# A change to a kernel

A Trainium2 kernel in raw Bass. Each change is traced through the code before it is run; then its result is given, and at the end why.

## The inputs

From the reference program:

~~~python
kernel_name = 'mk_gnn_preln_d4_gnn_r32_31e075'
~~~

The reference program's inputs, by name, type and shape:

~~~text
x: float32 [3125, 128]
src: int32 [50000]
dst: int32 [50000]
L0_gnn_W_lin: float32 [128, 128]
L0_gnn_W_agg: float32 [128, 128]
L1_gnn_W_l1: float32 [256, 128]
L1_gnn_b_l1: float32 [256]
L1_gnn_W_r1: float32 [256, 128]
L1_gnn_W_l2: float32 [256, 256]
L1_gnn_b_l2: float32 [256]
L1_gnn_W_r2: float32 [256, 256]
L1_gnn_res1_W: float32 [256, 128]
L1_gnn_res1_b: float32 [256]
L1_gnn_res2_W: float32 [256, 128]
L1_gnn_res2_b: float32 [256]
L1_gnn_fc1_W: float32 [256, 256]
L1_gnn_fc1_b: float32 [256]
L1_gnn_fc2_W: float32 [256, 256]
L1_gnn_fc2_b: float32 [256]
L1_gnn_fc3_W: float32 [128, 256]
L1_gnn_fc3_b: float32 [128]
L2_gnn_W_self: float32 [128, 128]
L2_gnn_b_self: float32 [128]
L2_gnn_W_nei: float32 [128, 128]
L2_gnn_b_nei: float32 [128]
L3_gnn_W: float32 [128, 128]
L3_gnn_W_self: float32 [128, 128]
L3_gnn_a_in: float32 [4, 64]
L3_gnn_a_out: float32 [4, 64]
L3_gnn_bias: float32 [128]
L3_gnn_ln_gamma: float32 [128]
L3_gnn_ln_beta: float32 [128]
~~~

## The kernel

This version passes the check below. Parts that the changes do not touch are left out, as marked.

~~~python
from contextlib import ExitStack
import numpy as np
import concourse.bass as bass
from concourse import mybir
F32 = mybir.dt.float32
F16 = mybir.dt.float16
BF16 = mybir.dt.bfloat16
I32 = mybir.dt.int32
ALU = mybir.AluOpType
ACT = mybir.ActivationFunctionType
AX_X = mybir.AxisListType.X
P = 128
N_NODES, N_EDGES, D = 3125, 50000, 128
TILES = -(-N_NODES // P)
NP_ = TILES * P
# ... lines 16 to 18 left out
GROUP = 8
SLOTS = 2 * GROUP
LAP = 4
BANDS = 2
BW = NP_ // BANDS
BQ = 4
# ... lines 25 to 29 left out
CH = tuple(chunk_bound(b) for b in BUCKETS)
CHUNKS = max(CH)
ST = tuple(c // SLOTS for c in CH)
GR = tuple(c // GROUP for c in CH)
LP = tuple(c // (GROUP * LAP) for c in CH)
SB = (0, ST[0])
GB = (0, GR[0])
# ... lines 37 to 39 left out
RING = 3
HALVES = 2 * RING
BLK = 400
NBLK = NP_ // BLK
HEADS, HD = 4, 32
H1 = 256
SC = 4 * HEADS
SPLIT = 3
ROW_ATT = D + SPLIT * HEADS
RING1 = 3
NEG_BIG = -float(2.0 ** 100)
BANK = 512
DEG_COL = NP_
LAST = BUCKETS[0] - 1
C_ID, C_TRI, C_TRII, C_IOTA, C_ONE, C_PID = 0, 128, 256, 384, 384 + CHUNKS, 384 + CHUNKS + 128
C_PICK = C_PID + 1
C_ALL = C_PICK + HEADS * P
BASE = 8
SIGNS = SPLIT * HEADS + 2 * BASE + BASE // 2
# ... lines 59 to 61 left out
W_AT = {}
# ... lines 63 to 67 left out
BCOL = {"b_l1": 0, "b_l2": 2, "res1": 4, "res2": 6, "fc1": 8, "fc2": 10}
# ... lines 69 to 78 left out
def gnn_kernel(nc, edges, x_in, consts, steps, weights, bias_cols, bias_rows, attn, out):
    with ExitStack() as ctx:
        def sb(name, shape, dt=F32):
            return ctx.enter_context(nc.sbuf_tensor(name, shape, dt))
        def sem(name):
            return ctx.enter_context(nc.semaphore(name))
        def dram(name, shape, dt=F32):
            return nc.dram_tensor(name, shape, dt, kind="Internal").ap()
        PS = ctx.enter_context(nc.psum_tensor("PS", [P, 8 * BANK], F32))
        cst = sb("cst", [P, C_ALL])
        ident, tri, tri_incl = cst[:, C_ID:C_ID + P], cst[:, C_TRI:C_TRI + P], cst[:, C_TRII:C_TRII + P]
        iota = cst[:, C_IOTA:C_IOTA + CHUNKS]
        ones = cst[:, C_ONE:C_ONE + P]
        pid = cst[:, C_PID:C_PID + 1]
        ident_b = sb("ident_b", [P, P], BF16)
# ... lines 94 to 99 stand in the diff
        brow = sb("brow", [P, ROWS, D])
        rowsum = sb("rowsum", [P, D])
        attn_sb = sb("attn_sb", [P, SC])
        Wx = sb("Wx", [P, SC])
        x = sb("x", [P, TILES, D])
        h = sb("h", [P, TILES, D])
        rdeg = sb("rdeg", [P, NP_])
        st = sb("st", [P, 8, TILES])
        parts = sb("parts", [P, 2, TILES, SPLIT * HEADS])
        src_deg = sb("src_deg", [P, TILES])
        part_h = sb("part_h", [P, TILES * HEADS], BF16)
        rden = sb("rden", [P, 2, TILES * HEADS])
        idx = sb("idx", [P, 2, CHUNKS], I32)
        key = sb("key", [P, 2, CHUNKS])
        tile_off = sb("tile_off", [1, 2, CHUNKS], I32)
        chunk_tile = sb("chunk_tile", [P, 2, CHUNKS], F16)
        tile_sel = sb("tile_sel", [TILES, 2, CHUNKS])
        cnt = sb("cnt", [P, 6, CELLS])
        cnt_i = sb("cnt_i", [P, 2, CELLS], I32)
        col = sb("col", [CELLS, 4])
        col_i = sb("col_i", [CELLS, 2], I32)
        score_buf = sb("score_buf", [P, 2, GROUP, SIGNS], BF16)
        exs = sb("exs", [P, 2, GROUP, SPLIT * HEADS], BF16)
        U0 = 4
        ACT_COLS = 3
        arena = sb("arena", [P, 29600])
        def view(at, width, rows=P):
            return arena[0:rows, at:at + width]
        hT = view(12800, NP_)
        h1T = view(0, 2 * NP_).rearrange("p (c n) -> p c n", c=2)
        agg2T = view(2 * NP_, 2 * NP_).rearrange("p (c n) -> p c n", c=2)
        aggT = view(16000, NP_)
        scr = aggT.rearrange("p (t f) -> p t f", t=TILES)
        rest = view(0, NP_).rearrange("p (t f) -> p t f", t=TILES)
        spread = view(NP_, NP_).rearrange("p (t n) -> p t n", t=TILES)
        dst_sum = rdeg[:, :]
        def three(a):
            return [a[:, s * NP_ // 2:(s + 1) * NP_ // 2].bitcast(BF16).rearrange("p (t f) -> p t f", t=TILES)
                    for s in range(SPLIT)]
        h_flat = h[:, :, :].rearrange("p t f -> p (t f)")
        narrow = three(view(16000, SPLIT * NP_ // 2))
        wide = (three(view(19200, SPLIT * NP_ // 2)),
                [a.bitcast(BF16).rearrange("p (t f) -> p t f", t=TILES)
                 for a in (h_flat[:, 0:NP_ // 2], h_flat[:, NP_ // 2:NP_], view(16000, NP_ // 2))])
        rest2 = view(2 * NP_, 2 * NP_).rearrange("p (c n) -> p c n", c=2)
        strips = [view(24000 + s * NP_ // 2, NP_ // 2).bitcast(F16) for s in range(RING)]
        halves = [view(24000 + s * BW // 2, BW // 2).bitcast(F16) for s in range(HALVES)]
        place_at = ((0, 5000, 10000, 20800, 22000, 22200, 22648), (0, 10000, 20000, 21600, 22800, 24800, 25248))
        steps_h = view(26400, BW // 2).bitcast(F16)
# ... lines 149 to 154 left out
        A0 = [view(g * U0 * CHUNKS // 2, U0 * CHUNKS // 2, EP).bitcast(F16).rearrange("p (j c) -> p j c", j=U0)
              for g in range(4)]
        B0 = view(3584, 16 * P, EP).bitcast(F16).rearrange("p (g j k c) -> p g j k c", g=4, j=U0, k=2)
        eq0 = view(5632, 8 * P, EP).bitcast(F16).rearrange("p (g j c) -> p g j c", g=4, j=U0)
        dst_in = view(6656, CH[1])
        RING_D, RING_A = GROUP, 4
        QW = BW // BQ
        src_quarter, dst_low, hi_i = view(0, CH[1]), view(CH[1], CH[1]), view(2 * CH[1], CH[1])
        oh_d = [view(7200 + s * QW // 2, QW // 2).bitcast(F16) for s in range(RING_D)]
        oh_s = [view(8800 + s * BQ * P // 2, BQ * P // 2).bitcast(F16) for s in range(RING_D)]
        stage = [view(11424 + s * BW // 2, BW // 2).bitcast(F16) for s in range(RING_A)]
        blk = view(20800, 8 * BLK).rearrange("p (x o c n) -> p x o c n", x=2, o=2, c=2)
        EDGE = [HEADS * c for c in CH]
# ... lines 168 to 172 left out
        rT = view(27488, 2 * HEADS * P, TILES).rearrange("p (d h e) -> p d h e", d=2, h=HEADS)
# ... lines 174 to 177 left out
        def heads(at, d):
            return big[:, at * EDGE[d]:(at + 1) * EDGE[d]].rearrange("p (h k) -> p h k", h=HEADS)
        def pairs(at, d):
            return big[:, at * EDGE[d]:(at + 2) * EDGE[d]].rearrange("p (q k) -> p q k", q=2 * HEADS)
        mrb = [big[:, 0:3 * e].bitcast(BF16).rearrange("p (s q k) -> p s q k", s=SPLIT, q=2 * HEADS) for e in EDGE]
        cmax = [heads(3, d) for d in range(2)]
        mr = [pairs(4, d) for d in range(2)]
# ... lines 185 to 187 left out
               for e in EDGE]
        ex = [heads(8, d) for d in range(2)]
        sender = [view(16128, e).rearrange("p (h k) -> p h k", h=HEADS) for e in EDGE]
        reset = [view(16128 + e, e // 2).rearrange("p (a k) -> p a k", a=2) for e in EDGE]
# ... lines 192 to 202 stand in the diff
        ohT = G_flat[:, 0:LAP * GROUP * P // 2].bitcast(BF16).rearrange("p (g j e) -> p g j e", g=LAP, j=GROUP)
        A = dram("A", [NP_, NP_], F16)
        order0 = dram("order0", [P * CH[0], 1], I32)
        T_att = [dram(f"T_att{d}", [NP_, ROW_ATT]) for d in range(2)]
# ... lines 207 to 226 left out
        strip_here = [sem(f"strip_here{s}") for s in range(RING)]
# ... lines 228 to 232 left out
        table = {n: sem(f"table_{n}") for n in ("att0", "att1")}
        digits_ready = sem("digits_ready")
        centred, squared, senders_summed = sem("centred"), sem("squared"), sem("senders_summed")
        round_done = sem("round_done")
# ... lines 237 to 244 left out
        fc3_summed, z_ready, log_ready = sem("fc3_summed"), sem("z_ready"), sem("log_ready")
        out2_summed = sem("out2_summed")
        wx_summed, wx_ready = sem("wx_summed"), sem("wx_ready")
        proj_summed, proj_ready = sem("proj_summed"), sem("proj_ready")
# ... lines 249 to 257 stand in the diff
        oh_again, turned, ohT_ready = sem("oh_again"), sem("turned"), sem("ohT_ready")
        er_summed, er_ready = sem("er_summed"), sem("er_ready")
        arg_ready, ex_ready, exb_ready = sem("arg_ready"), sem("ex_ready"), sem("exb_ready")
        ex_here = sem("ex_here")
# ... lines 262 to 265 left out
        dve_link = linker(nc.vector, dve_step)
# ... lines 267 to 272 left out
        def place_views(d):
            m, s, pr, ev, cl, cm, ed = place_at[d]
            c = BUCKETS[d]
            return (view(m, c * EC // 2, EP).bitcast(F16), view(s, c * EC // 2, EP).bitcast(F16),
                    view(pr, PROD * EC, EP).rearrange("p (a b) -> p a b", a=PROD),
                    view(ev, 3 * EC, EP).bitcast(I32).rearrange("p (a b) -> p a b", a=3),
                    view(cl, EC // 2, EP).bitcast(F16), view(cm, CH[d], c),
                    view(ed, 2 * EC, EP).bitcast(I32).rearrange("p (a b) -> p a b", a=2))
        def place_dve(v, d):
# ... lines 282 to 286 left out
            if d == 0:
                dve_link(v.tensor_scalar(ev_i[:, 0, :], dst_i, 7, None, ALU.arith_shift_right))
                dve_link(v.tensor_copy(cell_h, ev_i[:, 0, :]))
            else:
                v.tensor_scalar(ev_i[:, 0, :], src_i, 7, None, ALU.arith_shift_right)
                dve_link(v.tensor_scalar(ev_i[:, 1, :], dst_i, float(BW), None, ALU.is_ge))
                dve_link(v.scalar_tensor_tensor(cell_h, ev_i[:, 0, :], float(BANDS), ev_i[:, 1, :], ALU.mult, ALU.add))
# ... lines 294 to 301 left out
            v.tensor_tensor(n, end, before, ALU.subtract).then_inc(counts_ready, 1)
# ... lines 303 to 305 left out
            dve_link(v.tensor_scalar(k_i, n_i, 7, None, ALU.arith_shift_right))
            dve_link(v.tensor_copy(chunks, k_i))
            dve_link(v.tensor_tensor(before, PS[0:EP, EARLIER:EARLIER + c], before, ALU.subtract))
            dve_link(v.tensor_scalar(col_i[0:c, 0:1], PS[0:c, TOTAL:TOTAL + 1], float(P - 1), float(P), ALU.add, ALU.max))
            dve_link(v.tensor_scalar(col_i[0:c, 1:2], col_i[0:c, 0:1], 7, None, ALU.arith_shift_right))
# ... lines 311 to 315 left out
            dve_link(v.tensor_tensor(first, upto, chunks, ALU.subtract))
            dve_link(v.tensor_scalar(first, first, float(P), -1.0, ALU.mult, ALU.add))
# ... lines 318 to 336 left out
            for t in range(c):
                if done + t >= PROD:
                    v.wait_ge(prod_used, done + t - PROD + 1)
                v.scalar_tensor_tensor(prod[:, t % PROD, :], s3[:, t, :], first[:, t:t + 1], m3[:, t, :],
                                       ALU.add, ALU.mult).then_inc(prod_ready, 1)
# ... lines 342 to 365 left out
        def place_counts_pe(t, d):
# ... lines 367 to 371 left out
            t.matmul(PS[0:c, TOTAL:TOTAL + 1], n, ones[0:EP, 0:1], start=True, stop=True).then_inc(counts_summed, 1)
# ... lines 373 to 420 left out
        def permute_pe(t):
            for k in (4, 5):
                clear_bank(t, k)
            with t.Fori(0, LAPS0) as i:
                for g in range(4):
                    t.wait_ge(payload_ready, 4 * i + g + 1)
                    for j in range(U0):
                        for k in range(2):
                            at = (4 + k) * BANK
# ... lines 430 to 478 left out
        def build_act(a):
            a.sem_inc(slot_free, BANDS)
            a.wait_ge(sorted_ready, 1)
            for c in range(CELLS):
# ... lines 483 to 489 left out
                a.copy(out_, s).then_inc(cell_out, 1)
                a.wait_ge(cell_out, c + 1)
                a.activation(s, s, ACT.Copy, scale=0.0).then_inc(slot_free, 1)
        HT_BLOCKS = -(-TILES // 4)
        def count_pool(p):
            p.wait_ge(lo_ready, 1)
            for c in range(CELLS):
                at = dst_sum[:, c % BANDS * BW:(c % BANDS + 1) * BW]
                p.wait_ge(cell_out, c + 1)
                if c < BANDS:
                    p.tensor_copy(at, stage[c % RING_A]).then_inc(cell_counted, 1)
                else:
                    p.wait_ge(cell_counted, c - BANDS + 1)
                    p.tensor_tensor(at, at, stage[c % RING_A], ALU.add).then_inc(cell_counted, 1)
# ... lines 504 to 521 left out
        def build_sp(sp):
            for c in range(CELLS):
                k, b = c // BANDS, c % BANDS
                sp.wait_ge(cell_out, c + 1)
                sp.dma_start(A[k * P:(k + 1) * P, b * BW:(b + 1) * BW], stage[c % RING_A]).then_inc(a_written[c % RING_A], 16)
            for s in range(RING_A):
                sp.wait_ge(a_written[s], 16 * len(range(s, CELLS, RING_A)))
        def strips_sp(sp, n):
            for k in range(TILES):
                g = n * TILES + k
                if g >= RING:
                    sp.wait_ge(strip_used, g - RING + 1)
                    if TILES <= g - RING < 2 * TILES:
                        sp.wait_ge(strip_counted, g - RING - TILES + 1)
                c = slice(k * P, (k + 1) * P)
                if n < 2:
                    sp.dma_start(strips[g % RING], A[c, :]).then_inc(strip_here[g % RING], 16)
                else:
                    sp.dma_start_transpose(strips[g % RING].unsqueeze(1), A[:, c]).then_inc(strip_here[g % RING], 16)
# ... lines 541 to 549 left out
        def dense_pe(t, n, ready, aside):
            for k in range(TILES):
                g = n * TILES + k
                ready(k)
                t.wait_ge(strip_here[g % RING], 16 * (g // RING + 1))
                for s in range(SPLIT):
                    for a0 in range(0, NP_, BANK):
                        a1 = min(a0 + BANK, NP_)
# ... lines 558 to 571 left out
        def ht_act(a, n):
            for m in range(HT_BLOCKS):
                w = ht_width(m)
                a.wait_ge(hT_summed, HT_BLOCKS * n + m + 1)
                a.copy(hT[:, m * BANK:m * BANK + w], PS[:, SORT:SORT + w]).then_inc(hT_ready, 1)
# ... lines 577 to 579 left out
        def split_act(a, n):
            a.wait_ge(h_ready, n + 1)
            done = SPLIT_FROM[n]
            def hi(g):
                c0, c1 = SPLITS[g]
                a.copy(narrow[0][:, c0:c1, :], h[:, c0:c1, :]).then_inc(hi_ready, 1)
            def mid(g):
                c0, c1 = SPLITS[g]
                a.wait_ge(mid_rest, done + g + 1)
                a.copy(narrow[1][:, c0:c1, :], rest[:, c0:c1, :]).then_inc(mid_ready, 1)
# ... lines 590 to 619 left out
        def count_src_dve(v):
            for k in range(TILES):
                g = TILES + k
                v.wait_ge(strip_here[g % RING], 16 * (g // RING + 1))
                v.tensor_reduce(src_deg[:, k:k + 1], strips[g % RING], AX_X, ALU.add).then_inc(strip_counted, 1)
# ... lines 625 to 643 left out
        def means_dve(v, n):
            v.wait_ge(strip_used, (n + 1) * TILES)
            v.tensor_tensor(aggT, PS[:, 0:NP_], rdeg[:, :], ALU.mult).then_inc(agg_ready, 1)
        def h1_turn_pe(t):
            for n in range(TURNS):
# ... lines 649 to 653 left out
                for k in range(4 * m, min(4 * m + 4, TILES)):
                    at = bank * BANK + (k - 4 * m) * P
# ... lines 656 to 665 left out
        def h1_split_act(a):
            def hi(n):
                bank, _, p = h1_of(n)
                a.wait_ge(h1_turned, n + 1)
                a.copy(p[0], bank).then_inc(hi_ready, 1)
            def mid(n):
                _, left, p = h1_of(n)
                a.wait_ge(mid_rest, H1_MID + n + 1)
                a.copy(p[1], left).then_inc(mid_ready, 1)
# ... lines 675 to 679 left out
        def h1_split_dve(v):
            def mid(n):
                bank, left, p = h1_of(n)
                v.wait_ge(hi_ready, H1_HI + n + 1)
                v.tensor_tensor(left, bank, p[0], ALU.subtract).then_inc(mid_rest, 1)
            def lo(n):
                _, left, p = h1_of(n)
                v.wait_ge(mid_ready, H1_MID + n + 1)
                v.tensor_tensor(p[2], left, p[1], ALU.subtract).then_inc(lo_ready, 1)
# ... lines 689 to 694 left out
        def wide_pe(t):
            t.wait_ge(lo_ready, H1_LO + TURNS)
            w = BW // BQ
            for n in range(BANDS * TILES):
                b, k = n // TILES, n % TILES
                t.wait_ge(half_here[n % HALVES], 16 * (n // HALVES + 1))
                for c in range(2):
                    if b and k == 0:
                        t.wait_ge(agg_ready, 2 + c + 1)
                    for s in range(SPLIT):
                        for q in range(BQ):
                            at = (c * BQ + q) * BANK
# ... lines 707 to 711 left out
        def wide_dve(v):
            for b in range(BANDS):
                v.wait_ge(half_used, (b + 1) * TILES)
                for c in range(2):
                    n = slice(b * BW, (b + 1) * BW)
                    w = BW // BQ
                    v.tensor_tensor(agg2T[:, c, n].rearrange("p (q n) -> p q n", q=BQ), slot(c),
                                    rdeg[:, n].rearrange("p (q n) -> p q n", q=BQ), ALU.mult).then_inc(agg_ready, 1)
# ... lines 720 to 722 left out
        def norm_dve(v, n, relu):
# ... lines 724 to 726 left out
            for t in PARTS_T:
                v.tensor_tensor(h[:, t, :], src[:, t, :], bc(st[:, 0, t], D), ALU.subtract).then_inc(centred, 1)
# ... lines 729 to 756 left out
        def first_split(p):
# ... lines 758 to 761 left out
            p.tensor_tensor(narrow[2], left, narrow[1], ALU.subtract).then_inc(lo_ready, 1)
        def norm_act(a, n):
# ... lines 764 to 767 left out
            a.activation(st[:, 2, :], st[:, 1, :], ACT.Sqrt, bias=eps[:, 0:1], scale=1.0 / D).then_inc(std_ready, 1)
# ... lines 769 to 778 left out
        def wt(name, c=0, width=P):
            at = W_AT[name] + c
            return W[:, at:at + width]
        def lin_pe(t, bank, terms, sem_=None):
# ... lines 783 to 788 left out
        def elu_act(a, n, X, bname):
            a.wait_ge(lin_ready, n)
            for ob in range(2):
                last = a.activation(blk[:, X, 0, ob, :], PS[:, (2 * X + ob) * BANK:(2 * X + ob) * BANK + BLK], ACT.Exp,
                                    bias=bcol[:, BCOL[bname] + ob:BCOL[bname] + ob + 1])
            last.then_inc(exp_ready, 1)
        def elu_dve(v, n, X, bname, dest, res=None):
# ... lines 796 to 807 left out
            for ob in range(2):
                at = (4 + 2 * X + ob) * BANK
                c = BCOL[res[0]] + ob
                last = v.scalar_tensor_tensor(dest[:, ob, :], PS[:, at:at + BLK], bcol[:, c:c + 1], e[:, ob, :],
# ... lines 812 to 816 left out
        def sage1_pe(t):
            with t.Fori(0, PAIRS) as i:
                for X in range(2):
                    t.wait_ge(act_done, 2 * i + 1 + X)
                    lin_pe(t, 2 * X, [("l1", 0, aggT[:, cols(i, X)]), ("r1", 0, hT[:, cols(i, X)])], lin_ready)
        def chain_pe(t):
            with t.Fori(0, PAIRS) as i:
                for X in range(2):
                    c = cols(i, X)
                    t.wait_ge(act_done, 10 + 6 * i - 1 + X)
                    lin_pe(t, 4 + 2 * X, [("res1", 0, hT[:, c])])
# ... lines 828 to 832 left out
                for X in range(2):
                    t.wait_ge(act_done, 10 + 6 * i + 3 + X)
                    lin_pe(t, 4 + 2 * X, [("res2", 0, hT[:, cols(i, X)])])
# ... lines 836 to 840 left out
        def chain_act(a):
            with a.Fori(0, PAIRS) as i:
                for n, name in enumerate(("b_l2", "fc1", "fc2")):
# ... lines 844 to 849 left out
        def chain_dve(v):
            with v.Fori(0, PAIRS) as i:
                for X in range(2):
                    elu_dve(v, 8 + 6 * i + X + 1, X, "b_l2", blk[:, X, 1, :, :], ("res1", 4 * i + X + 1))
                for X in range(2):
# ... lines 855 to 860 stand in the diff
            def bring(i, half):
                n = GB[d] + 2 * i + half
                a.wait_ge(scores_here, n + 1)
                a.wait_ge(sT_summed, n + 1)
                a.copy(score_buf[:, half, :, 0:SPLIT * HEADS], sE[d][:, bass.ds(i * SLOTS + half * GROUP, GROUP), :]) \
                    .then_inc(scores_brought, 1)
            def take(i, half):
                a.wait_ge(sT_summed, 2 + GB[d] + 2 * i + half + 1)
                bank = PS[0:SIGNS, (4 + 2 * half) * BANK:(5 + 2 * half) * BANK].bitcast(BF16)
                a.copy(sT[0:SIGNS, half * GROUP:(half + 1) * GROUP, :],
                       bank.rearrange("p (j e) -> p j e", j=GROUP)).then_inc(sT_ready, 1)
            bring(0, 0)
            with a.Fori(0, ST[d] - 1) as i:
                bring(i, 1)
                take(i, 0)
                bring(i + 1, 0)
                take(i, 1)
            bring(ST[d] - 1, 1)
            take(ST[d] - 1, 0)
            take(ST[d] - 1, 1)
        def top_pe(t, d):
            def turn(i, half):
                at = (4 + 2 * half) * BANK
                t.wait_ge(scores_brought, GB[d] + 2 * i + half + 1)
                t.wait_ge(digits_ready, 2 * (GB[d] + 2 * i + half) + 2)
                bank = PS[0:SIGNS, at:at + BANK].bitcast(BF16)
                for j in range(GROUP):
                    last = t.transpose(bank[:, j * P:(j + 1) * P], score_buf[:, half, j, :], ident_b[:, :])
                last.then_inc(sT_summed, 1)
            def mask(i, half):
                n = 2 * (SB[d] + i) + half
                t.wait_ge(sT_ready, n + 1)
                for q in range(UNITS):
                    s = half * GROUP + q // 2 * QUAD
                    t.wait_ge(reduced, n * UNITS + q + 1)
                    for hd in range(q % 2 * 2, q % 2 * 2 + 2):
                        last = t.matmul(PS[:, hd * BANK:(hd + 1) * BANK], pick[:, hd, :],
                                        sT[:, s:s + QUAD, :].rearrange("p j e -> p (j e)"), start=True, stop=True)
                    last.then_inc(masked_ready, 1)
            turn(0, 0)
            with t.Fori(0, ST[d] - 1) as i:
                turn(i, 1)
                mask(i, 0)
                turn(i + 1, 0)
                mask(i, 1)
            turn(ST[d] - 1, 1)
            mask(ST[d] - 1, 0)
            mask(ST[d] - 1, 1)
            t.wait_ge(masked_ready, UNITS * (GB[d] + GR[d]))
            t.drain().then_inc(round_done, 1)
        def top_dve(v, d):
            def digits(i, half):
# ... lines 913 to 922 stand in the diff
                for q in units:
                    v.wait_ge(masked_ready, (2 * (SB[d] + i) + half) * UNITS + q + 1)
                    u = q % 2 * 2
                    v.tensor_reduce(cmax[d][:, u:u + 2, bass.ds(i * SLOTS + half * GROUP + q // 2 * QUAD, QUAD)],
                                    PS[:, u * BANK:(u + 2) * BANK].rearrange("p (h k e) -> p h k e", h=2, k=QUAD),
                                    AX_X, ALU.max).then_inc(reduced, 1)
            first, second = range(0, UNITS // 2), range(UNITS // 2, UNITS)
            digits(0, 0)
            digits(0, 1)
            with v.Fori(0, ST[d] - 1) as i:
                for half in range(2):
                    reduce(i, half, first)
                    digits(i + 1, half)
# ... lines 936 to 942 stand in the diff
            v.tensor_tensor(reset[d][:, 0, 1:CH[d]], ct[:, 1:CH[d]], ct[:, 0:CH[d] - 1], ALU.not_equal)
            dve_link(v.tensor_tensor(reset[d][:, 1, 0:CH[d] - 1], ct[:, 1:CH[d]], ct[:, 0:CH[d] - 1], ALU.not_equal))
            dve_link(v.tensor_scalar(reset[d], reset[d], NEG_BIG, None, ALU.mult))
            for hd in range(HEADS):
                v.tensor_tensor_scan(mr[d][:, hd, :], reset[d][:, 0, :], cmax[d][:, hd, :], NEG_BIG, ALU.add, ALU.max)
                last = v.tensor_tensor_scan(mr[d][:, HEADS + hd, ::-1], reset[d][:, 1, ::-1], cmax[d][:, hd, ::-1], NEG_BIG,
# ... lines 949 to 964 stand in the diff
                    dve_link(v.tensor_tensor(mr[d], mr[d], mrb[d][:, k, :, :], ALU.subtract))
            v.nop().then_inc(mrb_ready, 1)
            n0 = GB[d]
            def one_hot(i, b):
# ... lines 969 to 971 left out
                v.tensor_tensor(eq[:, b % LAP, :, :], steps_at.unsqueeze(1).to_broadcast([P, GROUP, P]),
                                key[:, d, c].unsqueeze(2).to_broadcast([P, GROUP, P]), ALU.is_equal) \
                    .then_inc(oh_again, 1)
            def take(i, b):
# ... lines 976 to 978 left out
                at = (4 + b % 2) * BANK
                v.tensor_reduce(er[d][:, :, c].rearrange("p q k -> p k q"),
                                PS[:, at:at + 24 * GROUP].rearrange("p (k s q) -> p k q s", s=SPLIT, q=8), AX_X,
# ... lines 982 to 987 left out
                    take(i, b)
            for b in range(LAP):
                if b + AHEAD_OH < LAP:
# ... lines 991 to 1006 stand in the diff
                n = n0 + LAP * i + b
                t.wait_ge(oh_again, n + 1)
                t.wait_ge(ohT_ready, n + 1)
# ... lines 1010 to 1013 left out
            def take(i, b):
# ... lines 1015 to 1017 left out
                for j in range(GROUP):
                    at = (4 + b % 2) * BANK + 24 * j
                    k = bass.ds((i * LAP + b) * GROUP + j, 1)
                    last = t.matmul(PS[:, at:at + 24].rearrange("p (s q) -> p s q", s=SPLIT), ohT[:, b, j, :],
# ... lines 1022 to 1033 left out
        def guard_act(a, d):
            with a.Fori(0, LP[d]) as i:
                for b in range(LAP):
                    n = GB[d] + LAP * i + b
# ... lines 1038 to 1040 left out
                    a.copy(ohT[:, b, :, :], bank.rearrange("p (j e) -> p j e", j=GROUP)).then_inc(ohT_ready, 1)
            a.wait_ge(arg_ready, d + 1)
            a.activation(ex[d], ex[d], ACT.Exp).then_inc(ex_ready, 1)
        ALL_GROUPS = sum(GR)
        FLYING = 4
        PER = GROUP // FLYING
        def stream_pool(p):
            def gather(n):
                d, b = int(n >= GR[0]), n % RING1
                if n == 0:
                    p.wait_ge(order0_ready, 1)
                    for name in ("att0", "att1"):
                        p.wait_ge(table[name], 32)
                if n >= RING1:
                    p.wait_ge(spilled1[b], 16 * (n // RING1))
                    p.wait_ge(scores_here, n - RING1 + 1)
                for j in range(GROUP):
                    k = (n - GB[d]) * GROUP + j
# ... lines 1059 to 1066 left out
            def keep(n):
# ... lines 1068 to 1071 left out
                p.tensor_copy(sE[d][:, g:g + GROUP, :], ring1[:, b, :, D:]).then_inc(scores_here, 1)
# ... lines 1073 to 1085 left out
        def weighted_dve(v, d):
# ... lines 1087 to 1094 left out
            with v.Fori(0, LP[d]) as i:
                v.wait_ge(scaled_ready, GB[d] + RING2 * i + 1)
# ... lines 1097 to 1099 left out
                for b in range(RING2):
# ... lines 1101 to 1110 left out
                    v.tensor_tensor(g, g, ex_at[:, b * GROUP:(b + 1) * GROUP, :].unsqueeze(3)
                                    .to_broadcast([P, GROUP, HEADS, HD]), ALU.mult).then_inc(scaled_ready, 1)
        def weighted_act(a, d):
            for b in range(RING1):
                a.wait_ge(spilled1[b], 16 * len(range(b, GB[d] + GR[d], RING1)))
            def bring(i, b):
                a.wait_ge(weighed, GB[d] + RING2 * i + b + 1)
                c = bass.ds((GB[d] + i * RING2 + b) * (GROUP * ROW_ATT), GROUP * ROW_ATT)
                a.dma_start(ring2[:, b, :, :].rearrange("p j f -> p (j f)"), spill[:, c]).then_inc(back[b], 16)
            def cast(i, b):
                a.wait_ge(oh_third, GB[d] + RING2 * i + b + 1)
# ... lines 1122 to 1124 left out
                a.copy(OHw[:, half, :, :], OH[:, half * GROUP:(half + 1) * GROUP, :]).then_inc(oh_cast, 1)
# ... lines 1126 to 1135 left out
        def weighted_pe(t, d):
            clear_psum(t)
            with t.Fori(0, LP[d]) as i:
                for b in range(RING2):
# ... lines 1140 to 1147 left out
                    for j in range(GROUP):
                        at = bass.ds(tiles[j] * (SPLIT * HEADS) + DEG_COL, SPLIT * HEADS)
                        last = add_to(t, PS[:, at], OHw[:, b % 2, j, :], exs[:, b % 2, j, :])
                    last.then_inc(weighed, 1)
            t.wait_ge(weighed, RING2 + GB[d] + GR[d])
            t.drain().then_inc(weighted_done, 1)
        def weighted_out_dve(v, d):
# ... lines 1155 to 1162 left out
            dve_link(v.tensor_tensor(hv, PS[:, 0:NP_].rearrange("p (n f) -> p n f", f=HD),
                                     rden[:, 1, :].unsqueeze(2).to_broadcast([P, n, HD]), ALU.mult))
# ... lines 1165 to 1167 left out
        def _(sp):
# ... lines 1169 to 1176 left out
            sp.dma_start(W[:, :], weights).then_inc(loaded_w, 16)
            sp.dma_start(bcol[:, :], bias_cols).then_inc(loaded_b, 16)
            sp.dma_start(brow[:, :, :], bias_rows.unsqueeze(0).to_broadcast([P, ROWS, D])).then_inc(loaded_b, 16)
# ... lines 1180 to 1185 left out
            sp.wait_ge(half_used, BANDS * TILES)
# ... lines 1187 to 1192 left out
            for d in range(2):
                rows = T_att[d].rearrange("(t p) f -> p t f", p=P)
                sp.dma_start(rows[:, :, 0:D], h[:, :, :]).then_inc(table[f"att{d}"], 16)
                sp.dma_start(rows[:, :, D:], parts[:, d, :, :]).then_inc(table[f"att{d}"], 16)
# ... lines 1197 to 1199 left out
                .then_inc(stored, 16)
            sp.dma_start(out[(TILES - 1) * P:N_NODES, :], x[0:TAIL, TILES - 1, :]).then_inc(stored, 16)
            sp.wait_ge(stored, 32)
        @block.gpsimd
# ... lines 1204 to 1209 stand in the diff
            p.dma_start(order0.rearrange("(p k) o -> p (k o)", p=P), pads).then_inc(pads_written, 16)
            p.wait_ge(loaded_x, 16 * TILES)
            first_norm(p)
            p.wait_ge(placed, 1)
# ... lines 1214 to 1226 left out
        def _(v):
# ... lines 1228 to 1239 left out
            dve_link(v.tensor_copy(ident_b[:, :], ident))
# ... lines 1241 to 1244 left out
            dve_link(v.tensor_scalar(idx[:, 1, :], idx[:, 1, :], BANDS - 1, None, ALU.bitwise_and))
            dve_link(v.scalar_tensor_tensor(idx[:, 1, :], idx[:, 1, :], float(BW), dst_in, ALU.mult, ALU.add))
            def row(a):
                return a.unsqueeze(1).to_broadcast([P, TILES, D])
            ps3 = PS[:, 0:NP_].rearrange("p (t f) -> p t f", t=TILES)
# ... lines 1250 to 1261 left out
            dve_link(v.tensor_tensor(h[:, :, :], ps3, bc(st[:, 6, :], D), ALU.mult))
# ... lines 1263 to 1278 left out
            split_dve(v, 2)
            spread_src_dve(v)
            means_dve(v, 2)
            v.wait_ge(out2_summed, 1)
# ... lines 1283 to 1288 stand in the diff
            dve_link(v.tensor_copy(score[:, :, :], PS[:, 7 * BANK:7 * BANK + TILES * SC]
                                   .rearrange("p (t c) -> p t c", t=TILES)))
            for d in range(2):
                left = score[:, :, 8 * d:8 * d + HEADS]
                kept = rden[:, 0, :].rearrange("p (t h) -> p t h", h=HEADS)
                ph = part_h[:, :].rearrange("p (t h) -> p t h", h=HEADS)
                for k in range(SPLIT):
# ... lines 1296 to 1298 left out
                    if k < SPLIT - 1:
                        dve_link(v.tensor_tensor(kept, left, part, ALU.subtract))
# ... lines 1301 to 1307 left out
            v.wait_ge(order0_here, 16)
            k0 = idx[:, 0, 0:CH[0]]
            dve_link(v.tensor_scalar(k0, back_i, 255, None, ALU.bitwise_and))
            dve_link(v.tensor_scalar(key[:, 0, 0:CH[0]], k0, -1.0, None, ALU.add))
# ... lines 1312 to 1337 stand in the diff
            norm_dve(v, 4, False)
            dve_link(v.tensor_tensor(h[:, :, :], h[:, :, :], row(brow[:, ROW["gamma"], :]), ALU.mult))
            v.tensor_tensor(x[:, :, :], x[:, :, :], h[:, :, :], ALU.add).then_inc(x_final, 1)
        @block.tensor
        def _(t):
# ... lines 1343 to 1350 left out
            t.wait_ge(wx_ready, 1)
# ... lines 1352 to 1358 left out
            t.wait_ge(slot_free, BANDS + CELLS)
# ... lines 1360 to 1390 left out
            node_major(t, [(hT, wt("L0_lin")), (aggT, wt("L0_agg"))], out0_summed)
# ... lines 1392 to 1398 left out
            t.wait_ge(agg_ready, 2 + 2 * BANDS)
# ... lines 1400 to 1410 left out
            t.wait_ge(agg_ready, 2 + 2 * BANDS + 1)
            t.wait_ge(hT_ready, 3 * HT_BLOCKS)
            node_major(t, [(hT, wt("L2_self")), (aggT, wt("L2_nei"))], out2_summed)
# ... lines 1414 to 1416 left out
            t.wait_ge(wx_ready, 1)
            for k in range(TILES):
                last = t.matmul(PS[:, 7 * BANK + k * SC:7 * BANK + (k + 1) * SC], hT[:, k * P:(k + 1) * P], Wx[:, :],
                                start=True, stop=True)
            last.then_inc(score_summed, 1)
            node_major(t, [(hT, wt("L3_W"))], proj_summed)
            t.wait_ge(proj_ready, 1)
            node_major(t, [(hT, wt("L3_self"))], self_summed)
            t.wait_ge(self_ready, 1)
            for d in range(2):
                for hd in range(HEADS):
                    at = (d * HEADS + hd) * P
# ... lines 1429 to 1440 stand in the diff
                t.wait_ge(den_ready, d + 1)
        @block.scalar
        def _(a):
            a.wait_ge(wx_summed, 1)
            a.copy(Wx[:, :], PS[:, 6 * BANK:6 * BANK + SC]).then_inc(wx_ready, 1)
# ... lines 1446 to 1453 left out
            a.activation(h[:, :, :], PS[:, 0:NP_].rearrange("p (t f) -> p t f", t=TILES), ACT.Square) \
# ... lines 1455 to 1465 left out
            act_link(a.activation(scr, scr, ACT.Exp, scale=-1.0))
            a.activation(scr, scr, ACT.Ln, bias=1.0).then_inc(log_ready, 1)
            norm_act(a, 2)
            split_act(a, 2)
            ht_act(a, 2)
            norm_act(a, 3)
            a.wait_ge(hT_summed, HT_DONE + 1)
# ... lines 1473 to 1480 stand in the diff
def pack_consts():
    c = np.zeros((P, C_ALL), np.float32)
    c[:, C_ID:C_ID + P] = np.eye(P)
    c[:, C_TRI:C_TRI + P] = np.triu(np.ones((P, P)), 1)
    c[:, C_TRII:C_TRII + P] = np.triu(np.ones((P, P)), 0)
# ... lines 1486 to 1488 left out
    for part in range(SPLIT):
        for hd in range(HEADS):
            c[part * HEADS + hd, C_PICK + hd * P:C_PICK + (hd + 1) * P] = 1.0
    node = np.arange(P) + 1
    at = SPLIT * HEADS
    for digit, values in ((node % BASE, BASE), (node // BASE % BASE, BASE), (node // BASE ** 2, BASE // 2)):
        other = np.where(digit[None, :] != np.arange(values)[:, None], NEG_BIG, 0.0)
        c[at:at + values, C_PICK:C_ALL] = np.tile(other, (1, HEADS))
        at += values
# ... lines 1498 to 1509 left out
def pack_bias_cols(g):
    names = {"b_l1": "b_l1", "b_l2": "b_l2", "res1": "res1_b", "res2": "res2_b", "fc1": "fc1_b", "fc2": "fc2_b"}
    c = np.zeros((P, B_ALL), np.float32)
    for n, at in BCOL.items():
        c[:, at:at + 2] = g("L1_gnn_" + names[n]).reshape(2, P).T
    return c
def pack_attn(g):
    c = np.zeros((P, SC), np.float32)
    for d, name in enumerate(("L3_gnn_a_in", "L3_gnn_a_out")):
        for role in range(2):
            for hd in range(HEADS):
                c[hd * HD:(hd + 1) * HD, d * 8 + role * HEADS + hd] = g(name)[hd, role * HD:(role + 1) * HD]
    return c
def kernel(**inp):
# ... lines 1524 to 1529 left out
    arrays = {"edges": np.stack([g("src"), g("dst")]), "x_in": g("x"), "consts": pack_consts(),
              "steps": np.tile(np.arange(BW, dtype=np.float16), (P, 1)),
# ... lines 1532 to 1539 left out
~~~

## The check

Each version is built for the chip and then run in the instruction-level simulator with its race detector on. The run must end, and the outputs must be finite and agree with the reference within bounds. A version can fail by a data race, a semaphore race, a deadlock, NaN or inf, wrong values, a read of memory that it has not written, or a refusal by the build. The simulator fills memory that was never written with NaN and refuses most reads of bytes that still belong to an earlier tile.

## Change 1, to the kernel above

~~~diff
--- before.py
+++ after.py
@@ -94,6 +94,7 @@
         pick = sb("pick", [P, HEADS, P], BF16)
         zeros = sb("zeros", [P, BANK], BF16)
         eps = sb("eps", [P, 2])
+        big_col = sb("big_col", [P, 1])
         W = sb("W", [P, W_ALL])
         bcol = sb("bcol", [P, B_ALL])
         bcol_m1 = sb("bcol_m1", [P, B_ALL])
@@ -192,11 +193,18 @@
         comb = rdeg[:, :].rearrange("p (t f) -> p t f", t=TILES)
         sE = [a[:, 0:SPLIT * e // 2].bitcast(BF16).rearrange("p (k c) -> p k c", c=SPLIT * HEADS)
               for a, e in ((h[:, :, :].rearrange("p t f -> p (t f)"), EDGE[0]), (W, EDGE[1]))]
-        low = [W[:, at:at + c].bitcast(BF16).rearrange("p (k n) -> p k n", n=2) for at, c in ((2688, CH[0]), (3104, CH[1]))]
-        high = [W[:, at:at + c // 2].bitcast(BF16) for at, c in ((3552, CH[0]), (3760, CH[1]))]
+        low = W[:, 2688:2688 + CH[0]].bitcast(BF16).rearrange("p (k n) -> p k n", n=2)
+        high = W[:, 3104:3104 + CH[0] // 2].bitcast(BF16)
         digit_i = view(18816, 4 * CHUNKS).bitcast(I32).rearrange("p (n k) -> p n k", n=4)
         figures = W[:, 3984:3984 + BASE // 2].bitcast(BF16)
         eq = OH_flat.bitcast(BF16).rearrange("p (g j e) -> p g j e", g=LAP, j=GROUP)
+        score_row = view(0, HEADS * NP_).rearrange("p (h n) -> p h n", h=HEADS)
+        dense_strip = [view(at, NP_ // 2).bitcast(F16) for at in (16128, 12800, 14400)]
+        dense_junk = [view(at, BW // 2).bitcast(BF16) for at in (17728, 21568)]
+        send_w = view(21056, HEADS * P).rearrange("p (h m) -> p h m", h=HEADS)
+        dense_max = W[:, 3990:3990 + 2 * HEADS * TILES].rearrange("p (b h t) -> p b h t", b=2, h=HEADS)
+        mT = view(28512, HEADS * P, TILES).rearrange("p (h e) -> p h e", h=HEADS)
+        BROW_CUT = (slice(0, 3 * BANK), slice(3 * BANK, NP_))
         steps_at = PS[:, 7 * BANK:7 * BANK + P]
         ex_at = PS[:, 7 * BANK + P:7 * BANK + P + RING2 * GROUP * HEADS].rearrange("p (k h) -> p k h", h=HEADS)
         OHw = G_flat[:, 0:GROUP * P].bitcast(BF16).rearrange("p (g j e) -> p g j e", g=2, j=GROUP)
@@ -249,9 +257,12 @@
         score_summed, parts_ready = sem("score_summed"), sem("parts_ready")
         self_summed, self_ready = sem("self_summed"), sem("self_ready")
         rT_summed, rT_ready = sem("rT_summed"), sem("rT_ready")
+        brow_summed, brow_read = sem("brow_summed"), [sem(f"brow_read{c}") for c in range(2)]
+        mask_ready, dense_used = sem("mask_ready"), sem("dense_used")
+        recv_read = sem("recv_read")
         sT_summed, sT_ready = sem("sT_summed"), sem("sT_ready")
         masked_ready, reduced = sem("masked_ready"), sem("reduced")
-        recv_summed, mr_ready, mrb_ready = sem("recv_summed"), sem("mr_ready"), sem("mrb_ready")
+        recv_summed, mrb_ready = sem("recv_summed"), sem("mrb_ready")
         scores_here, scores_brought = sem("scores_here"), sem("scores_brought")
         landed1 = [[sem(f"landed1_{b}_{q}") for q in range(4)] for b in range(RING1)]
         spilled1 = [sem(f"spilled1_{b}") for b in range(RING1)]
@@ -855,6 +866,72 @@
                     elu_dve(v, 8 + 6 * i + 2 + X + 1, X, "fc1", blk[:, X, 1, :, :])
                 for X in range(2):
                     elu_dve(v, 8 + 6 * i + 4 + X + 1, X, "fc2", agg2T[:, :, cols(i, X)], ("res2", 4 * i + 2 + X + 1))
+        def brow_pe(t):
+            t.wait_ge(wx_ready, 2)
+            for hd in range(HEADS):
+                for c, cut in enumerate(BROW_CUT):
+                    if hd:
+                        t.wait_ge(brow_read[c], hd)
+                    for a0 in range(cut.start, cut.stop, BANK):
+                        a1 = min(a0 + BANK, cut.stop)
+                        last = t.matmul(PS[:, a0:a1], send_w[:, hd, :], hT[:, a0:a1], start=True, stop=True)
+                    last.then_inc(brow_summed, 1)
+        def dense_fetch(a, k):
+            a.dma_start(dense_strip[k % RING], A[k * P:(k + 1) * P, :]).then_inc(strip_here[k % RING], 16)
+        def mask_slot(b):
+            return PS[:, b * BQ * BANK:b * BQ * BANK + BW]
+        def dense_act(a):
+            dense_fetch(a, 0)
+            for hd in range(HEADS):
+                a.wait_ge(brow_summed, 2 * hd + 2)
+                a.copy(score_row[:, hd, BROW_CUT[1]], PS[:, BROW_CUT[1]]).then_inc(brow_read[1], 1)
+            for k in range(1, RING):
+                dense_fetch(a, k)
+            a.wait_ge(brow_read[0], HEADS)
+            a.wait_ge(brow_read[1], HEADS)
+            for k in range(TILES):
+                a.wait_ge(strip_here[k % RING], 16 * ((3 * TILES + k) // RING + 1))
+                for b in range(BANDS):
+                    n = BANDS * k + b
+                    if n >= BANDS:
+                        a.wait_ge(dense_used, HEADS * (n - BANDS + 1))
+                    band = slice(b * BW, (b + 1) * BW)
+                    a.activation(mask_slot(b), dense_strip[k % RING][:, band], ACT.Relu,
+                                 bias=big_col[:, 0:1], scale=NEG_BIG).then_inc(mask_ready, 1)
+                if k + RING < TILES:
+                    a.wait_ge(mask_ready, BANDS * (k + 1))
+                    dense_fetch(a, k + RING)
+        DENSE = BANDS * TILES * HEADS
+        def dense_dve(v):
+            for hd in range(HEADS):
+                v.wait_ge(brow_summed, 2 * hd + 1)
+                v.tensor_copy(score_row[:, hd, BROW_CUT[0]], PS[:, BROW_CUT[0]]).then_inc(brow_read[0], 1)
+            for c in range(2):
+                v.wait_ge(brow_read[c], HEADS)
+            for k in range(TILES):
+                for b in range(BANDS):
+                    v.wait_ge(mask_ready, BANDS * k + b + 1)
+                    band = slice(b * BW, (b + 1) * BW)
+                    for hd in range(HEADS):
+                        n = (BANDS * k + b) * HEADS + hd
+                        if n >= 2:
+                            v.wait_ge(dense_used, n - 1)
+                        v.tensor_tensor_reduce(dense_junk[n % 2], score_row[:, hd, band], mask_slot(b), 1.0, NEG_BIG,
+                                               ALU.subtract, ALU.max, dense_max[:, b, hd, k:k + 1]) \
+                            .then_inc(dense_used, 1)
+            v.wait_ge(dense_used, DENSE)
+            v.tensor_tensor(dense_max[:, 0, :, :], dense_max[:, 0, :, :], dense_max[:, 1, :, :], ALU.max) \
+                .then_inc(dense_used, 1)
+            v.wait_ge(rT_summed, 2)
+            turned_max = PS[0:TILES, 0:HEADS * P].rearrange("p (h e) -> p h e", h=HEADS)
+            dve_link(v.tensor_tensor(mT, turned_max, rT[:, 1, :, :], ALU.add))
+            v.scalar_tensor_tensor(mT, mT, 0.2, mT, ALU.mult, ALU.max).then_inc(rT_ready, 1)
+        def tile_max_pe(t):
+            t.wait_ge(dense_used, DENSE + 1)
+            for hd in range(HEADS):
+                last = t.transpose(PS[0:TILES, hd * P:(hd + 1) * P], dense_max[:, 0, hd, :], ident)
+            last.then_inc(rT_summed, 1)
+            t.wait_ge(rT_ready, 2)
         QUAD = 4
         UNITS = 2 * GROUP // QUAD
         def top_act(a, d):
@@ -913,10 +990,10 @@
                 c = bass.ds(i * SLOTS + half * GROUP, GROUP)
                 to = score_buf[:, half, :, SPLIT * HEADS:]
                 v.tensor_tensor(to[:, :, 0:2 * BASE].rearrange("p j (n a) -> p j n a", n=2),
-                                low[d][:, c, :].unsqueeze(3).to_broadcast([P, GROUP, 2, BASE]),
+                                low[:, c, :].unsqueeze(3).to_broadcast([P, GROUP, 2, BASE]),
                                 figures.unsqueeze(1).unsqueeze(1).to_broadcast([P, GROUP, 2, BASE]), ALU.is_equal) \
                     .then_inc(digits_ready, 1)
-                v.tensor_tensor(to[:, :, 2 * BASE:], high[d][:, c].unsqueeze(2).to_broadcast([P, GROUP, BASE // 2]),
+                v.tensor_tensor(to[:, :, 2 * BASE:], high[:, c].unsqueeze(2).to_broadcast([P, GROUP, BASE // 2]),
                                 figures[:, 0:BASE // 2].unsqueeze(1).to_broadcast([P, GROUP, BASE // 2]), ALU.is_equal) \
                     .then_inc(digits_ready, 1)
             def reduce(i, half, units):
@@ -936,7 +1013,7 @@
                     reduce(i, half, second)
             for half in range(2):
                 reduce(ST[d] - 1, half, range(UNITS))
-        def guard_dve(v, d):
+        def chunk_max_dve(v, d):
             ct = chunk_tile[:, d, 0:CH[d]]
             v.memset(reset[d][:, 0, 0:1], 0.0)
             v.memset(reset[d][:, 1, CH[d] - 1:CH[d]], 0.0)
@@ -949,16 +1026,21 @@
                                             ALU.add, ALU.max)
             dve_link(last)
             dve_link(v.tensor_tensor(cmax[d], mr[d][:, 0:HEADS, :], mr[d][:, HEADS:, :], ALU.max))
-            v.wait_ge(recv_summed, d + 1)
+        def guard_dve(v, d):
             recv = PS[:, 0:4 * BANK].rearrange("p (h k) -> p h k", h=HEADS)[:, :, 0:CH[d]]
-            v.tensor_copy(mr[d][:, HEADS:, :], recv)
-            dve_link(v.tensor_tensor(mr[d][:, 0:HEADS, :], recv, cmax[d], ALU.add))
-            v.scalar_tensor_tensor(mr[d][:, 0:HEADS, :], mr[d][:, 0:HEADS, :], 0.2, mr[d][:, 0:HEADS, :], ALU.mult, ALU.max) \
-                .then_inc(mr_ready, 1)
-            v.tensor_tensor(sender[d], sE[d][:, :, 0:HEADS].rearrange("p k h -> p h k"),
-                            sE[d][:, :, HEADS:2 * HEADS].rearrange("p k h -> p h k"), ALU.add).then_inc(mr_ready, 1)
-            v.wait_ge(mr_ready, 2 * d + 2)
-            dve_link(v.tensor_tensor(sender[d], sender[d], sE[d][:, :, 2 * HEADS:].rearrange("p k h -> p h k"), ALU.add))
+            if d == 0:
+                chunk_max_dve(v, d)
+                v.wait_ge(recv_summed, 1)
+                v.tensor_copy(mr[d][:, HEADS:, :], recv)
+                dve_link(v.tensor_tensor(mr[d][:, 0:HEADS, :], recv, cmax[d], ALU.add))
+                dve_link(v.scalar_tensor_tensor(mr[d][:, 0:HEADS, :], mr[d][:, 0:HEADS, :], 0.2, mr[d][:, 0:HEADS, :],
+                                                ALU.mult, ALU.max))
+            else:
+                v.wait_ge(recv_summed, 2)
+                v.tensor_copy(mr[d][:, HEADS:, :], recv).then_inc(recv_read, 1)
+                v.wait_ge(recv_summed, 3)
+                v.wait_ge(recv_read, 1)
+                dve_link(v.tensor_copy(mr[d][:, 0:HEADS, :], recv))
             for k in range(SPLIT):
                 dve_link(v.tensor_copy(mrb[d][:, k, :, :], mr[d]))
                 if k < SPLIT - 1:
@@ -991,16 +1073,27 @@
                     one_hot(LP[d] - 1, b + AHEAD_OH)
                 take(LP[d] - 1, b)
             v.wait_ge(er_ready, 2 + GB[d] + GR[d])
+            v.wait_ge(scores_here, GB[d] + GR[d])
+            dve_link(v.tensor_tensor(sender[d], sE[d][:, :, 0:HEADS].rearrange("p k h -> p h k"),
+                                     sE[d][:, :, HEADS:2 * HEADS].rearrange("p k h -> p h k"), ALU.add))
+            dve_link(v.tensor_tensor(sender[d], sender[d], sE[d][:, :, 2 * HEADS:].rearrange("p k h -> p h k"), ALU.add))
             dve_link(v.tensor_tensor(ex[d], sender[d], er[d][:, HEADS:, :], ALU.add))
             dve_link(v.scalar_tensor_tensor(ex[d], ex[d], 0.2, ex[d], ALU.mult, ALU.max))
             dve_link(v.tensor_tensor(ex[d], ex[d], er[d][:, 0:HEADS, :], ALU.subtract))
             v.tensor_scalar(ex[d], ex[d], 0.0, None, ALU.min).then_inc(arg_ready, 1)
         def guard_pe(t, d):
-            t.wait_ge(reduced, 2 + UNITS * (GB[d] + GR[d]))
+            if d == 0:
+                t.wait_ge(reduced, 2 + UNITS * GR[0])
             for hd in range(HEADS):
                 last = t.matmul(PS[:, hd * BANK:hd * BANK + CH[d]], rT[:, d, hd, :], tile_sel[:, d, 0:CH[d]],
                                 start=True, stop=True)
             last.then_inc(recv_summed, 1)
+            if d:
+                t.wait_ge(recv_read, 1)
+                for hd in range(HEADS):
+                    last = t.matmul(PS[:, hd * BANK:hd * BANK + CH[d]], mT[:, hd, :], tile_sel[:, d, 0:CH[d]],
+                                    start=True, stop=True)
+                last.then_inc(recv_summed, 1)
             t.wait_ge(mrb_ready, d + 1)
             n0 = GB[d]
             def turn(i, b):
@@ -1204,6 +1297,7 @@
         def _(p):
             p.memset(x[:, TILES - 1, :], 0.0).then_inc(x_cleared, 1)
             p.memset(zeros[:, :], 0.0)
+            p.memset(big_col[:, :], -NEG_BIG)
             p.memset(eps[:, :], 1e-5).then_inc(zeros_ready, 1)
             pads = view(28800, CH[0]).bitcast(I32)
             pool_link(p.memset(pads, 0))
@@ -1283,6 +1377,10 @@
             dve_link(v.tensor_tensor(h[:, :, :], ps3, row(rowsum[:, :]), ALU.add))
             dve_link(v.scalar_tensor_tensor(x[:, :, :], h[:, :, :], 0.0, x[:, :, :], ALU.max, ALU.add))
             norm_dve(v, 3, True)
+            v.wait_ge(wx_ready, 1)
+            for hd in range(HEADS):
+                last = v.tensor_scalar(send_w[:, hd, :], ones, Wx[:, 8 + hd:9 + hd], None, ALU.mult)
+            last.then_inc(wx_ready, 1)
             v.wait_ge(hT_ready, HT_DONE + 1)
             v.wait_ge(score_summed, 1)
             v.wait_ge(scattered, 16 * EC)
@@ -1312,26 +1410,26 @@
             v.tensor_scalar(k0, back_i, 8, None, ALU.arith_shift_right).then_inc(order0_ready, 1)
             v.tensor_tensor(x[:, :, :], x[:, :, :], row(brow[:, ROW["beta"], :]), ALU.add)
             v.tensor_copy(figures, iota[:, 0:BASE])
-            for d in range(2):
-                whole = digit_i[:, 0, 0:CH[d]]
-                parts_i = digit_i[:, 1:, 0:CH[d]]
-                dve_link(v.tensor_scalar(whole, key[:, d, 0:CH[d]], 1.0, None, ALU.add))
-                v.tensor_scalar(parts_i[:, 0, :], whole, BASE - 1, None, ALU.bitwise_and)
-                v.tensor_scalar(parts_i[:, 1, :], whole, 3, BASE - 1, ALU.arith_shift_right, ALU.bitwise_and)
-                dve_link(v.tensor_scalar(parts_i[:, 2, :], whole, 6, None, ALU.arith_shift_right))
-                v.tensor_copy(low[d], parts_i[:, 0:2, :].rearrange("p n k -> p k n"))
-                dve_link(v.tensor_copy(high[d], parts_i[:, 2, :]))
+            whole = digit_i[:, 0, 0:CH[0]]
+            parts_i = digit_i[:, 1:, 0:CH[0]]
+            dve_link(v.tensor_scalar(whole, key[:, 0, 0:CH[0]], 1.0, None, ALU.add))
+            v.tensor_scalar(parts_i[:, 0, :], whole, BASE - 1, None, ALU.bitwise_and)
+            v.tensor_scalar(parts_i[:, 1, :], whole, 3, BASE - 1, ALU.arith_shift_right, ALU.bitwise_and)
+            dve_link(v.tensor_scalar(parts_i[:, 2, :], whole, 6, None, ALU.arith_shift_right))
+            v.tensor_copy(low, parts_i[:, 0:2, :].rearrange("p n k -> p k n"))
+            dve_link(v.tensor_copy(high, parts_i[:, 2, :]))
             v.wait_ge(rT_summed, 1)
             v.tensor_copy(rT[:, :, :, :],
                           PS[0:TILES, 0:2 * HEADS * P].rearrange("p (d h e) -> p d h e", d=2, h=HEADS)) \
                 .then_inc(rT_ready, 1)
+            dense_dve(v)
             dve_link(v.tensor_copy(steps_at, iota[:, 0:P]))
             v.sem_inc(scaled_ready, 1)
             v.sem_inc(reduced, 2)
             v.sem_inc(er_ready, 2)
+            top_dve(v, 0)
+            v.wait_ge(round_done, 1)
             for d in range(2):
-                top_dve(v, d)
-                v.wait_ge(round_done, d + 1)
                 guard_dve(v, d)
                 weighted_dve(v, d)
                 weighted_out_dve(v, d)
@@ -1429,12 +1527,14 @@
                     last = t.transpose(PS[0:TILES, at:at + P], score[:, :, 8 * d + HEADS + hd], ident)
             last.then_inc(rT_summed, 1)
             t.wait_ge(rT_ready, 1)
+            brow_pe(t)
+            tile_max_pe(t)
             t.sem_inc(sT_summed, 2)
             t.sem_inc(turned, LAP)
             t.sem_inc(er_summed, LAP)
             t.sem_inc(weighed, RING2)
+            top_pe(t, 0)
             for d in range(2):
-                top_pe(t, d)
                 guard_pe(t, d)
                 t.wait_ge(exb_ready, d + 1)
                 weighted_pe(t, d)
@@ -1473,8 +1573,9 @@
             a.copy(hT[:, :], PS[:, 0:NP_]).then_inc(hT_ready, 1)
             a.wait_ge(rT_ready, 1)
             a.sem_inc(ohT_ready, LAP)
+            dense_act(a)
+            top_act(a, 0)
             for d in range(2):
-                top_act(a, d)
                 guard_act(a, d)
                 weighted_act(a, d)
             norm_act(a, 4)
~~~

### Trace

1. Hunks in order.
 - `big_col` [P,1] is added.
 - `low`/`high` keep only d=0. New views: `score_row` (arena 0..12800), `dense_strip` (16128, 12800, 14400, 1600 words each), `dense_junk` (17728, 21568, 800 each), `send_w` (21056..21568), `dense_max` (W 3990..4190), `mT` (28512..29024, 25 rows), `BROW_CUT`.
 - Semaphores: `brow_summed`, `brow_read` x2, `mask_ready`, `dense_used`, `recv_read` in; `mr_ready` out.
 - New `brow_pe`, `dense_act`, `dense_dve`, `tile_max_pe`.
 - `digits` uses the single `low`/`high`; chunk maxima move to `chunk_max_dve`, d=0 only.
 - `guard_dve`/`guard_pe` split by d; `sender` moves behind `er_ready`.
 - Pool memsets `big_col`; DVE writes `send_w` and raises `wx_ready`; digits are made for d=0 only; `top_*` runs once.

2. Sizes. TILES=25, NP_=3200, BW=1600. The old offsets 2688/3104/3552 give CH=(416, 448), so EDGE=(1664, 1792). `rT` is 27488+1024=28512, so `mT` starts exactly behind it. `figures` ends at W 3988 and `dense_max` starts at 3990.

3. Does the dense maximum mean the same thing? For d=1 the cell is `src>>7`*BANDS plus the dst band, so A has src rows and dst columns. `Wx` column 8+hd is role 0 of d=1, the role whose parts go into the table as sender scores. `send_w` repeats that column 128 times, so the matmul puts the dst score on every partition. Relu(-2^100*A + 2^100) is 2^100 for no edge and 0 for a count of 1 or more. Subtract then max gives the neighbours' maximum per src, or about -2^100 with no neighbour. `mT` adds the receiver score and takes the leaky form, as the old code did per chunk. Everything is finite, and one-hot zeros times -0.2*2^100 are zero. The meaning is kept.

4. Who writes `send_w` and `big_col`? DVE waits `wx_ready` 1, writes four blocks, and raises it to 2 on the last; PE waits 2. The PE waits for 1 come from ACT's increment, and DVE's is behind that same value, so no threshold can be met by the wrong increment. `big_col` is set before `eps` with its `zeros_ready`; ACT already uses `eps` in its norms. Its own early wait is not printed.

5. `brow_pe`. For hd=0, banks 0-2 then banks 3-6 are written, giving `brow_summed` 1 and 2. DVE waits 2hd+1 and reads banks 0-2; ACT waits 2hd+2 and reads banks 3-6. For hd=1 the cut 0 write waits `brow_read[0]` 1, cut 1 waits `brow_read[1]` 1; hd=3 waits 3. 1536 is exactly a bank edge, so ACT and DVE never share a bank here. The prior reader of banks 0-1, the `rT` copy, is behind `rT_ready` 1.

6. Is `hT` destroyed early? Strips 1 and 2 lie on 12800..16000, which is `hT`. ACT issues those only after its hd=3 trip waited `brow_summed` 8, the last matmul. Strip 0 at 16128 lies over old `aggT`/`narrow`; ACT starts it after `rT_ready` 1, which follows PE's last reads and DVE's. Closed.

7. `strip_here` counts. Three passes of 25 strips precede, so slot s has 16*25. k=0 waits 16*(75//3+1)=416; k=12 waits 16*30=480; k=24 waits 16*34=544. Each slot has one DMA in flight: k+3 is issued after the wait for k and after `mask_ready` 2(k+1), when both reads ended. The Trainium skill warns about two in-flight DMAs sharing a semaphore; that does not occur.

8. Mask slots. Slot 0 is columns 0..1599 (banks 0-3), slot 1 is 2048..3647 (banks 4-7). ACT at n=2 waits `dense_used` 4, at n=49 waits 192; DVE at tile k, band b waits 2k+b+1. DVE's `dense_junk` reuse waits n-1. The sum of DVE steps is 200, the band merge makes 201, and `tile_max_pe` waits 201. One PSUM input per DVE instruction, so operands are legal under the skill's PSUM page.

9. `tile_max_pe` transposes [128,25] to 25x128 four times, all in bank 0, raising `rT_summed` to 2. DVE waits 2, forms `mT`, raises `rT_ready` to 2; PE waits 2 before `top_pe`. ACT's wait for 1 cannot confuse the two, since the second increment needs `dense_act`. No cycle appears.

10. Pool gathers run beside this phase. `ring1`'s address is left out. It cannot lie where `cmax` and `sender` lived beside it in the passing code, but whether it meets 21056..22368 or 28512..29024 is not printed; nor are `sT`, `G_flat` or W_ALL. No guess is made.

11. `guard_pe(1)` lost `t.wait_ge(reduced, ...)`. What now keeps its matmuls off banks 0-3 while `weighted_out_dve(0)` reads `PS[:, 0:NP_]`? Only `t.wait_ge(den_ready, d + 1)` at the loop's end. Earlier, `digits_ready` of d=1 came from DVE after that read. The line that raises `den_ready` is left out; if it sits on the denominator rather than behind the numerator, this races. Open.

12. Recv order for d=1: `recv_summed` 2, DVE copies with `recv_read` 1, PE waits it before overwriting the banks, `recv_summed` 3, second copy. The old `mr_ready` waits vanish with both increments. `sender` now waits `scores_here` GB+GR, all chunks of that direction; Pool's waits printed depend only on spills and its own copies, so this ends. `sender` uses `dve_link` between its dependent sums.

13. Single round: `round_done` 1 is raised by the one drain; `reduced` 2+4*GR[0] is d=0 only; no wait for d=1 counts of `masked_ready`, `sT_ready` or `digits_ready` remains in print.

14. Weighing. Every printed count closes. The riskiest new access is PE's write of banks 0-3 in `guard_pe(1)`, closed by `den_ready` if it follows the numerator read; next are the arena overlaps with unseen views. The forecast is a pass, with a data race as the main alternative.

Verdict before the run: it passes the check (chance of passing: 66 in 100).

### Result

The version passed the check. It also gave the right result on a Trainium2 chip.

## Why change 1 passed

A near version failed with a data race:

~~~text
PsumBankConflict: PSUM bank conflict (core 0): DVE READ(PS) and the earlier Activation WRITE(PS) both use PSUM bank 3, partitions 0-31, and nothing orders them: the earlier instruction is Activation instruction #851 and engine DVE is only synchronized with Activation instructions through #850.
Prior Instruction I-16077 : ACT Activation out=[dt.float32@PS_set+1600:[[4096, 128], [1, 1600]]] in=[dt.float16@arena_set+33856:[[59200, 128], [1, 1600]], dt.float32@big_col_set:[[1, 128], [1, 1]], -1267650600228229400000000000000, 0] func=ActivationFunctionType.Relu  update:S[mask_ready]++1
[cut]
~~~

From that version to this one (the hunks that bear on the fault; 2 others are left out):

~~~diff
--- before.py
+++ after.py
@@ -879,4 +879,6 @@
         def dense_fetch(a, k):
             a.dma_start(dense_strip[k % RING], A[k * P:(k + 1) * P, :]).then_inc(strip_here[k % RING], 16)
+        def mask_slot(b):
+            return PS[:, b * BQ * BANK:b * BQ * BANK + BW]
         def dense_act(a):
             dense_fetch(a, 0)
@@ -893,11 +895,12 @@
                     n = BANDS * k + b
                     if n >= BANDS:
-                        a.wait_ge(dense_used, n - BANDS + 1)
+                        a.wait_ge(dense_used, HEADS * (n - BANDS + 1))
                     band = slice(b * BW, (b + 1) * BW)
-                    a.activation(PS[:, band], dense_strip[k % RING][:, band], ACT.Relu,
+                    a.activation(mask_slot(b), dense_strip[k % RING][:, band], ACT.Relu,
                                  bias=big_col[:, 0:1], scale=NEG_BIG).then_inc(mask_ready, 1)
                 if k + RING < TILES:
                     a.wait_ge(mask_ready, BANDS * (k + 1))
                     dense_fetch(a, k + RING)
+        DENSE = BANDS * TILES * HEADS
         def dense_dve(v):
             for hd in range(HEADS):
@@ -911,12 +914,13 @@
                     band = slice(b * BW, (b + 1) * BW)
                     for hd in range(HEADS):
-                        last = v.tensor_tensor_reduce(dense_junk, score_row[:, hd, band], PS[:, band], 1.0, NEG_BIG,
-                                                      ALU.subtract, ALU.max, dense_max[:, b, hd, k:k + 1])
-                    last.then_inc(dense_used, 1)
-            v.wait_ge(dense_used, BANDS * TILES)
+                        n = (BANDS * k + b) * HEADS + hd
+                        if n >= 2:
+                            v.wait_ge(dense_used, n - 1)
+                        v.tensor_tensor_reduce(dense_junk[n % 2], score_row[:, hd, band], mask_slot(b), 1.0, NEG_BIG,
+                                               ALU.subtract, ALU.max, dense_max[:, b, hd, k:k + 1]) \
+                            .then_inc(dense_used, 1)
+            v.wait_ge(dense_used, DENSE)
             v.tensor_tensor(dense_max[:, 0, :, :], dense_max[:, 0, :, :], dense_max[:, 1, :, :], ALU.max) \
                 .then_inc(dense_used, 1)
-            v.wait_ge(table["att0"], 32)
-            v.wait_ge(table["att1"], 32)
             v.wait_ge(rT_summed, 2)
             turned_max = PS[0:TILES, 0:HEADS * P].rearrange("p (h e) -> p h e", h=HEADS)
~~~

The near version broke at the mask buffer in PSUM, which ACT fills one band ahead of DVE. The rule, from the Trainium skill's PSUM page, is that two engines must not use one bank and quadrant at the same time, even at different columns.

The near version wrote `PS[:, band]`. With BW 1600, band 0 is columns 0 to 1599 and band 1 is 1600 to 3199. Bank 3 is columns 1536 to 2047, so both bands touch it. The message shows this: ACT instruction #851 writes `PS_set+1600`, 1600 elements long, and DVE, synchronized only through #850, reads PS in bank 3. The DVE read is likely of band 0, since the message prints no columns for it. `mask_ready` orders a DVE read after its own band's write, not against the next band's.

`return PS[:, b * BQ * BANK:b * BQ * BANK + BW]` places band 0 in banks 0 to 3 and band 1 at column 2048, banks 4 to 7. Reuse of a slot is held by `a.wait_ge(dense_used, HEADS * (n - BANDS + 1))`: n=2 waits 4, the four reads of the first mask. The counter now rises once per head, so that factor is needed. The junk alternation belongs to the same edit, but the message does not concern it.

The trace in hindsight. The forecast was right. Step 8 decided it: slot 0 in banks 0 to 3, slot 1 in banks 4 to 7, with waits of 4 at n=2 and 192 at n=49, all of which recount correctly. The last step nevertheless named `guard_pe(1)` as riskiest, not the mask slots.

Step 12 is false in "depend only on spills and its own copies": the printed `gather` also waits `order0_ready` at 1 and each `table` at 32. Its conclusion that the wait ends stands.

Steps 10 and 11 rested on left-out lines. The pass means the checker met no conflict in either place; it does not show which unseen line orders `den_ready`. Step 4 likewise left an early ACT wait unprinted.

To carry over. When a change lets one engine fill a PSUM band while another reads its neighbour, convert each band's columns to 512-column banks and check that no bank is shared; disjoint columns are not enough.
